# A change to a kernel

A Trainium2 kernel in raw Bass. Each change is traced through the code before it is run; then its result is given, and at the end why.

## The inputs

The reference program's inputs, by name, type and shape:

~~~text
dense_ctx: float32 [512, 16]
ids: int32 [512, 64]
tbl_0: float32 [1000, 16]
tbl_1: float32 [1250, 16]
tbl_2: float32 [125000, 16]
tbl_3: float32 [1000, 16]
tbl_4: float32 [12500, 16]
tbl_5: float32 [125000, 16]
tbl_6: float32 [1250, 16]
tbl_7: float32 [125000, 16]
tbl_8: float32 [125000, 16]
tbl_9: float32 [125000, 16]
tbl_10: float32 [12500, 16]
tbl_11: float32 [1000, 16]
tbl_12: float32 [125000, 16]
tbl_13: float32 [125000, 16]
tbl_14: float32 [125000, 16]
tbl_15: float32 [1000, 16]
tbl_16: float32 [12500, 16]
tbl_17: float32 [125000, 16]
tbl_18: float32 [1250, 16]
tbl_19: float32 [1250, 16]
tbl_20: float32 [1250, 16]
tbl_21: float32 [125000, 16]
tbl_22: float32 [1000, 16]
tbl_23: float32 [125000, 16]
tbl_24: float32 [125000, 16]
tbl_25: float32 [1250, 16]
tbl_26: float32 [125000, 16]
tbl_27: float32 [1250, 16]
tbl_28: float32 [1250, 16]
tbl_29: float32 [12500, 16]
tbl_30: float32 [12500, 16]
tbl_31: float32 [12500, 16]
tbl_32: float32 [12500, 16]
tbl_33: float32 [125000, 16]
tbl_34: float32 [12500, 16]
tbl_35: float32 [12500, 16]
tbl_36: float32 [1000, 16]
tbl_37: float32 [1250, 16]
tbl_38: float32 [1000, 16]
tbl_39: float32 [12500, 16]
tbl_40: float32 [1000, 16]
tbl_41: float32 [1250, 16]
tbl_42: float32 [1250, 16]
tbl_43: float32 [1000, 16]
tbl_44: float32 [1250, 16]
tbl_45: float32 [1250, 16]
tbl_46: float32 [12500, 16]
tbl_47: float32 [12500, 16]
tbl_48: float32 [1250, 16]
tbl_49: float32 [1000, 16]
tbl_50: float32 [1000, 16]
tbl_51: float32 [12500, 16]
tbl_52: float32 [12500, 16]
tbl_53: float32 [1000, 16]
tbl_54: float32 [1000, 16]
tbl_55: float32 [1000, 16]
tbl_56: float32 [1000, 16]
tbl_57: float32 [1250, 16]
tbl_58: float32 [1000, 16]
tbl_59: float32 [1000, 16]
tbl_60: float32 [1250, 16]
tbl_61: float32 [1250, 16]
tbl_62: float32 [1250, 16]
tbl_63: float32 [1250, 16]
W_top1: float32 [400, 512]
b_top1: float32 [512]
W_top2: float32 [512, 256]
b_top2: float32 [256]
W_top3: float32 [256, 1]
L0_rec_W0: float32 [128, 4096]
L0_rec_b0: float32 [128]
L0_rec_W1: float32 [128, 8192]
L0_rec_b1: float32 [128]
L0_rec_W2: float32 [128, 8192]
L0_rec_b2: float32 [128]
~~~

## The kernel

This version passes the check below. Parts that the changes do not touch are left out, as marked.

~~~python
from contextlib import ExitStack
import numpy as np
import concourse.bass as bass
from concourse import mybir
F32 = mybir.dt.float32
F32R = mybir.dt.float32r
I32 = mybir.dt.int32
ALU = mybir.AluOpType
ACT = mybir.ActivationFunctionType
AX = mybir.AxisListType
P = 128
BATCH, FIELDS, EMBED, HID, DENSE = 512, 64, 16, 128, 16
COLS = 512
CHUNK_B = COLS // EMBED
CHUNKS = BATCH // CHUNK_B
HALF_B = CHUNK_B // 2
SHIFTS = 8
PAIR_SHIFTS = 4
QUAD = 4
GROUP_B = P // EMBED
BLOCKS = CHUNK_B // GROUP_B
X0_ROWS = 3 * FIELDS
X1_ROWS = HID + SHIFTS
L2_GROUPS = SHIFTS * SHIFTS // QUAD // QUAD
GROUPS = 1 + L2_GROUPS
ALL_GROUPS = CHUNKS * GROUPS
SPLIT_UNITS = 3
L1_SPLIT = SPLIT_UNITS * QUAD
L2_SPLIT = L2_GROUPS * SPLIT_UNITS * QUAD
SPLIT_TILES = L1_SPLIT + L2_SPLIT
L1_PLAIN, L2_PLAIN = QUAD, L2_GROUPS * QUAD
Z_SLOT = {0: 0, 1: 1, 3: 2}
SPLIT_SLOT = {1: 0, 3: 1, 2: 2}
L1_PAIR = {1: 0, 0: 1, 2: 2, 3: 3}
COPIES = PAIR_SHIFTS + SHIFTS
LAND_SLOTS = 3
LANDED = 2 * 16
W2_PART = 16
F_BLOCK = 8
HALF_BLOCKS = FIELDS // F_BLOCK
GRAM_BLOCKS = 2 * HALF_BLOCKS
PLAIN_BLOCKS = W2_PART // F_BLOCK
TOP1, TOP2 = 512, 256
def is_plain(k):
    return k % HALF_BLOCKS < PLAIN_BLOCKS
def splits_before(k):
    return sum(not is_plain(n) for n in range(k))
class Chunk:
    def __init__(self, n, r):
        self.n, self.r = n, r
        self.par = r % 2
    def plus(self, k):
        return Chunk(self.n, self.r + k)
    def is_(self, number):
        return isinstance(self.n, int) and 2 * self.n + self.r == number
    def count(self, per_chunk, more=0):
        if isinstance(self.n, int):
            return per_chunk * (2 * self.n + self.r) + more
        return self.n * (2 * per_chunk) + (per_chunk * self.r + more)
    def turn(self, per_turn, more=0):
        if isinstance(self.n, int):
            return per_turn * (self.n + self.r // 2) + more
        return self.n * per_turn + (per_turn * (self.r // 2) + more)
class Group:
    def __init__(self, chunk, j, k=None):
        self.chunk, self.j, self.k = chunk, j, k
        self.is_first = chunk.is_(0) and j == -1
    def count(self, per_group, more=0):
        return self.chunk.count(GROUPS * per_group, per_group * (1 + self.j) + more)
    def copies(self, more=0):
        return self.chunk.count(COPIES, PAIR_SHIFTS + self.k + more)
    def land_slot(self, n):
        return (PAIR_SHIFTS + self.k + n) % LAND_SLOTS
    def landed(self, n):
        return self.chunk.count(LANDED * COPIES // LAND_SLOTS, LANDED * ((PAIR_SHIFTS + self.k + n) // LAND_SLOTS + 1))
def layer1_group(c):
    if c.is_(0):
        return Group(c, -1, -PAIR_SHIFTS)
    if c.is_(1):
        return Group(c.plus(-1), 0, 0)
    return Group(c.plus(-1), 2, 4)
def layer2_group(c, i):
    if c.is_(0):
        return Group(c, i + 1, PAIR_SHIFTS + 2 * i)
    if i < 2 or c.is_(CHUNKS - 1):
        return Group(c, i, 2 * i)
    return Group(c, i + 1, PAIR_SHIFTS + 2 * i)
def build(nc, ids, field_info, tables, dense, w0a, w0b, w0a_split, w0b_split, w1, w1_split, w2, bias, wt1, wt1d, bt1, wt2, bt2, wt3, ident, mask, out):
    x0_scratch = nc.dram_tensor("x0_scratch", (CHUNKS, X0_ROWS, COLS), F32, kind="Internal").ap()
    x1_scratch = nc.dram_tensor("x1_scratch", (CHUNKS, X1_ROWS, COLS), F32, kind="Internal").ap()
    gram_scratch = nc.dram_tensor("gram_scratch", (HID, 2 * CHUNKS, FIELDS, HALF_B), F32, kind="Internal").ap()
    with ExitStack() as ctx:
        def sb(name, shape, dt=F32):
            return ctx.enter_context(nc.sbuf_tensor(name, shape, dt))
        def ps(name, shape):
            return ctx.enter_context(nc.psum_tensor(name, shape, F32))
        def sem(name):
            return ctx.enter_context(nc.semaphore(name))
        def sb_twice(name, other, shape):
            with nc.sbuf_tensor(other, shape, F32) as whole:
                pass
            return ctx.enter_context(nc.sbuf_tensor(name, shape, F32R)), whole
# ... lines 103 to 116 left out
        emb = sb("emb", [P, 2, HALF_B * EMBED])
        x0_shift = sb("x0_shift", [P, 2, SHIFTS, COLS])
        land = sb("land", [P, LAND_SLOTS, COLS])
        z = sb("z", [P, len(Z_SLOT), QUAD, COLS])
        z_hi = sb("z_hi", [P, len(SPLIT_SLOT), QUAD, COLS], F32R)
        z_lo, z_lo_whole = sb_twice("z_lo", "z_lo_whole", [P, len(SPLIT_SLOT), QUAD, COLS])
        z_sq = sb("z_sq", [FIELDS, COLS])
        x1 = sb("x1", [P, COLS])
        x2 = sb("x2", [P, COLS])
        x2t = sb("x2t", [P, COLS])
        blocks = sb("blocks", [P, 2, GROUP_B, FIELDS])
        gram = sb("gram", [P, FIELDS, HALF_B])
# ... lines 129 to 134 left out
        w0b_stage = z_flat[:, L1_SPLIT * HID:(L1_SPLIT + L1_PLAIN + 1) * HID]
        wt1_sb, wt1d_sb = x0_shift[:, 0, 0:3, :], x0_shift[0:DENSE, 0, 3, :]
        dense_sb = emb[0:DENSE, :, :].rearrange("p a n -> p (a n)")
        w2_first = x0_shift[:, 0, 4:8, :].rearrange("p k (t o) -> p (k t) o", o=HID)
        w2_parts = [w2_first] + [w_whole[:, k * W2_PART:(k + 1) * W2_PART, :] for k in range(3)]
        def gram_view(b):
            return b.rearrange("p q (h n) -> p (q h) n", h=CHUNKS // QUAD).rearrange("p c (f b) -> p c f b", f=F_BLOCK)
        gram_buffers = [gram_view(b) for b in (z[:, 0], z[:, 1], z[:, 2], x0_shift[:, 1, 0:QUAD], x0_shift[:, 1, QUAD:])]
        GRAM_BUFFERS = len(gram_buffers)
        gram_hi, gram_lo = ([gram_view(b[:, slot]) for slot in range(len(SPLIT_SLOT))] for b in (z_hi, z_lo))
        GRAM_SLOTS = len(gram_hi)
        wt2_sb = land[:, 0:2, :].rearrange("p a (h n) -> p (a h) n", h=2)
        h1, h2, y_sb = z[:, 2], z_lo_whole[:, 2], z_sq[0:1, :]
        acc1 = ps("acc1", [P, COLS])
        acc2 = ps("acc2", [P, COLS])
        operand = [ps("operand_even", [P, COLS]), ps("operand_odd", [P, COLS])]
        z_ps = ps("z_ps", [P, 2, COLS])
        turn_gram_ps = ps("turn_gram_ps", [P, COLS])
        x0t_ps = ps("x0t_ps", [P, 2 * BLOCKS, FIELDS])
        ids_in, const_in, w0_in, w1_in, w1_split_in, top_in = (sem(s) for s in ("ids_in", "const_in", "w0_in", "w1_in", "w1_split_in", "top_in"))
# ... lines 155 to 162 left out
        gathered = [sem("gathered_even"), sem("gathered_odd")]
        x0_stored = [sem("x0_stored_even"), sem("x0_stored_odd")]
        x0_loaded = [sem("x0_loaded_even"), sem("x0_loaded_odd")]
        x0_rest_loaded = [sem("x0_rest_loaded_even"), sem("x0_rest_loaded_odd")]
        x1_stored, gram_stored = sem("x1_stored"), sem("gram_stored")
        landed = [sem(f"landed_{s}") for s in range(LAND_SLOTS)]
        copied, squared = sem("copied"), sem("squared")
        formed = sem("formed")
        halves_formed = sem("halves_formed")
        rounded = sem("rounded")
        halves_rounded = sem("halves_rounded")
# ... lines 174 to 176 left out
        half_used = sem("half_used")
        x2_turned, x0_turned, gram_done = (sem(s) for s in ("x2_turned", "x0_turned", "gram_done"))
        x1_ready, x2_ready, x2t_ready, gram_staged = (sem(s) for s in ("x1_ready", "x2_ready", "x2t_ready", "gram_staged"))
        sum1_ready, sum2_ready, sum3_ready, block_ready = (sem(s) for s in ("sum1_ready", "sum2_ready", "sum3_ready", "block_ready"))
        bias3_ready = sem("bias3_ready")
        gram_loaded = [sem(f"gram_loaded_{s}") for s in range(GRAM_BUFFERS)]
        gram_used, sp_passed = sem("gram_used"), sem("sp_passed")
        top1_done, top2_done, top3_done = sem("top1_done"), sem("top2_done"), sem("top3_done")
        h1_ready, h2_ready, y_ready, y_stored = sem("h1_ready"), sem("h2_ready"), sem("y_ready"), sem("y_stored")
        block = ctx.enter_context(nc.Block())
        @block.sync
        def _(sp):
            def at(*offsets):
                return [x if isinstance(x, int) else sp.compute_val(x) for x in offsets]
            def wait_all(*waits):
                for s, value in [(s, at(value)[0]) for s, value in waits]:
                    sp.wait_ge(s, value)
                sp.sem_inc(sp_passed, 1)
            sp.dma_start(ids_sb, ids).then_inc(ids_in, 16)
            sp.dma_start(info_sb[:, :], field_info).then_inc(ids_in, 16)
            sp.dma_start(w_whole[:, 0:L1_SPLIT, :], w0a_split).then_inc(w0_in, 16)
            sp.dma_start(w0b_split_stage, w0b_split).then_inc(w0_in, 16)
            sp.dma_start(w0_sb[:, :, :], w0a).then_inc(w0_in, 16)
            sp.dma_start(w0b_stage, w0b).then_inc(w0_in, 16)
            sp.dma_start(w_whole[:, L1_SPLIT:, :], w1_split).then_inc(w1_split_in, 16)
            for t, s in ((bias_sb, bias), (ident_sb, ident), (mask_sb, mask)):
                sp.dma_start(t[:, :], s).then_inc(const_in, 16)
            sp.dma_start(w1_sb[:, :, :], w1).then_inc(w1_in, 16)
            def store_x0(c):
                offsets = at(*(c.count(X0_ROWS * COLS, s * (COLS // 2)) for s in range(2)))
                wait_all((gathered[c.par], c.turn(16 * HALF_B, 16 * HALF_B)))
                for s in range(2):
                    src = emb[s * FIELDS:(s + 1) * FIELDS, c.par, :].rearrange("p (r n) -> p r n", r=1)
                    dst = bass.AP(x0_scratch.tensor, offsets[s],
                                  [[COLS, FIELDS], [FIELDS * COLS, 3], [1, COLS // 2]])
                    sp.dma_start(dst, src.to_broadcast([FIELDS, 3, COLS // 2])).then_inc(x0_stored[c.par], 16)
            def load_copies(c, first, end, loaded, *waits):
                offset, = at(c.count(X0_ROWS * COLS, first * SHIFTS * COLS))
                wait_all(*waits)
                sp.dma_start(x0_shift[:, c.par, first:end], bass.AP(
                    x0_scratch.tensor, offset,
                    [[COLS, P], [SHIFTS * COLS, end - first], [1, COLS]])).then_inc(loaded[c.par], 16)
            def load_x0(c):
                waits = [(x0_stored[c.par], c.turn(32, 32))]
                if not (c.is_(0) or c.is_(1)):
                    waits.append((halves_formed, Group(c.plus(-2), 4).count(2, 2)))
                load_copies(c, 1, 5, x0_loaded, *waits)
            def load_x0_rest(c):
                load_copies(c, 5, SHIFTS, x0_rest_loaded)
            def load_x0_base(c):
                if c.is_(0) or c.is_(1):
                    load_copies(c, 0, 1, x0_rest_loaded)
                else:
                    load_copies(c, 0, 1, x0_rest_loaded,
                                (x0_turned, c.count(1, -1)))
            def load_pair(c, m):
                g = layer1_group(c)
                offsets = at(*(c.count(X0_ROWS * COLS, (half * (FIELDS + PAIR_SHIFTS) + m) * COLS) for half in range(2)))
                slot = g.land_slot(m)
                waits = []
                if not (c.is_(0) and m < LAND_SLOTS):
                    waits.append((copied, g.copies(m - LAND_SLOTS + 1)))
                if m == LAND_SLOTS:
                    waits.append((squared, c.count(1, 1)))
                wait_all(*waits)
                for half in range(2):
                    sp.dma_start(land[half * FIELDS:(half + 1) * FIELDS, slot, :], bass.AP(
                        x0_scratch.tensor, offsets[half], [[COLS, FIELDS], [1, COLS]])).then_inc(landed[slot], 16)
            def store_x1(c):
                offsets = at(c.count(X1_ROWS * COLS), c.count(X1_ROWS * COLS, HID * COLS))
                wait_all((x1_ready, c.count(1, 1)))
                for offset, n in zip(offsets, (HID, SHIFTS)):
                    sp.dma_start(bass.AP(x1_scratch.tensor, offset, [[COLS, n], [1, COLS]]),
                                 x1[0:n, :]).then_inc(x1_stored, 16)
            def load_shift(c, i):
                g, n = layer2_group(c, i // 2), i % 2
                offset, = at(c.count(X1_ROWS * COLS, i * COLS))
                waits = [(copied, g.copies(n - LAND_SLOTS + 1))]
                if i == 0:
                    waits.append((x1_stored, c.count(32, 32)))
                wait_all(*waits)
                sp.dma_start(land[:, g.land_slot(n), :], bass.AP(
                    x1_scratch.tensor, offset, [[COLS, P], [1, COLS]])).then_inc(landed[g.land_slot(n)], LANDED)
            def store_gram(c, half):
                offset, = at(c.count(2 * FIELDS * HALF_B, half * FIELDS * HALF_B))
                wait_all((gram_staged, c.count(BLOCKS, 2 * half + 2)))
                sp.dma_start(bass.AP(gram_scratch.tensor, offset,
                                     [[2 * CHUNKS * FIELDS * HALF_B, HID], [1, FIELDS * HALF_B]]),
                             gram[:, :, :].rearrange("p f b -> p (f b)")).then_inc(gram_stored, 16)
            def round_(c, near_end=False):
                prev, nxt = c.plus(-1), c.plus(1)
                load_x0(nxt)
                load_x0_rest(nxt)
                load_pair(nxt, 0)
                load_pair(nxt, 1)
                load_x0_base(nxt)
                if not c.is_(1):
                    store_gram(c.plus(-2), 1)
                load_pair(nxt, 2)
                load_pair(nxt, 3)
                for i in range(4, SHIFTS):
                    load_shift(c, i)
                store_gram(prev, 0)
                store_x1(nxt)
                for i in range(LAND_SLOTS):
                    load_shift(nxt, i)
                load_shift(nxt, 3)
                if not near_end:
                    store_x0(c.plus(2))
            c0, c1 = Chunk(0, 0), Chunk(0, 1)
            store_x0(c0)
            sp.wait_ge(x0_stored[0], 32)
            load_pair(c0, 0)
            load_x0(c0)
            load_pair(c0, 1)
            load_pair(c0, 2)
            load_x0_rest(c0)
            load_x0_base(c0)
            load_pair(c0, 3)
            store_x0(c1)
            load_x0(c1)
            for m in range(PAIR_SHIFTS):
                load_pair(c1, m)
            load_x0_rest(c1)
            store_x1(c0)
            load_x0_base(c1)
            for i in range(5):
                load_shift(c0, i)
            store_x1(c1)
            for t, s in ((bt1_sb[:, :], bt1), (bt2_sb[:, :], bt2), (wt3_sb[:, :], wt3)):
                sp.dma_start(t, s).then_inc(top_in, 16)
            for i in range(5, SHIFTS):
                load_shift(c0, i)
            for i in range(4):
                load_shift(c1, i)
            store_x0(c0.plus(2))
            round_(c1)
            with sp.Fori(0, (CHUNKS - 4) // 2) as n:
                round_(Chunk(n, 2))
                round_(Chunk(n, 3))
            end = Chunk(0, CHUNKS - 1)
            round_(end.plus(-1), near_end=True)
            for par in range(2):
                sp.wait_ge(x0_stored[par], 16 * CHUNKS)
            sp.dma_start(dense_sb, dense).then_inc(top_in, 16)
            sp.wait_ge(halves_formed, Group(end.plus(-1), 4).count(2, 2))
            sp.wait_ge(x0_turned, CHUNKS - 1)
            sp.dma_start(wt1_sb, wt1).then_inc(top_in, 16)
            sp.dma_start(wt1d_sb, wt1d).then_inc(top_in, 16)
            sp.dma_start(w2_parts[0], w2[:, 0:W2_PART, :]).then_inc(w2_in[0], 16)
            def load_gram(k):
                half, fb = k // HALF_BLOCKS, k % HALF_BLOCKS
                sp.dma_start(gram_buffers[k % GRAM_BUFFERS].rearrange("p c f b -> p c (f b)"), bass.AP(
                    gram_scratch.tensor, (half * CHUNKS * FIELDS + fb * F_BLOCK) * HALF_B,
                    [[2 * CHUNKS * FIELDS * HALF_B, HID], [FIELDS * HALF_B, CHUNKS], [1, F_BLOCK * HALF_B]],
                )).then_inc(gram_loaded[k % GRAM_BUFFERS], 16)
            def reload_gram(k):
                old = k - GRAM_BUFFERS
                if is_plain(old):
                    sp.wait_ge(gram_used, old + 1)
                else:
                    sp.wait_ge(gram_split, splits_before(old) + 1)
                load_gram(k)
            def load_w2(part, groups_used):
                sp.wait_ge(used, Group(end, groups_used).count(4))
                sp.dma_start(w2_parts[part], w2[:, part * W2_PART:(part + 1) * W2_PART, :]).then_inc(w2_in[part], 16)
            for i in range(4, SHIFTS - 1):
                load_shift(end, i)
            store_gram(end.plus(-2), 1)
            load_shift(end, SHIFTS - 1)
            load_w2(1, 1)
            load_w2(2, 2)
            store_gram(end.plus(-1), 0)
            load_w2(3, 3)
            sp.wait_ge(copied, CHUNKS * COPIES)
# ... lines 352 to 354 left out
            load_gram(0)
            store_gram(end.plus(-1), 1)
            load_gram(1)
            load_gram(2)
            store_gram(end, 0)
            sp.wait_ge(x0_turned, CHUNKS)
            load_gram(3)
            load_gram(4)
# ... lines 363 to 374 left out
        def _(pool):
            def begin_gathers(c):
                pool.wait_ge(rows_copied, c.count(1, 1))
                pool.sem_inc(gather_begun, 1)
            def gather(c, js):
                for j in js:
                    pool.indirect_dma_start(
                        out=emb[:, c.par, j * EMBED:(j + 1) * EMBED], out_offset=None, in_=tables,
                        in_offset=bass.IndirectOffsetOnAxis(ap=rows_chunk[:, c.par, j:j + 1], axis=0),
                    ).then_inc(gathered[c.par], 16)
            def low_part(g, pos):
                slot = SPLIT_SLOT[pos]
                pool.wait_ge(rounded, g.count(2, (pos + 1) // 2))
                pool.tensor_tensor(z_lo[:, slot], z[:, Z_SLOT[pos]], z_hi[:, slot].bitcast(F32),
                                   ALU.subtract).then_inc(subtracted, 1)
            def round_(c, look_up=True, groups=GROUPS):
                done = 0
                for j in range(groups):
                    for pos in (1, 3):
                        low_part(Group(c, j), pos)
                        if look_up and done == 0:
                            begin_gathers(c.plus(2))
                        if look_up:
                            upto = -(-HALF_B * (2 * j + pos // 2 + 1) // (2 * groups))
                            gather(c.plus(2), range(done, upto))
                            done = upto
            for c in (Chunk(0, 0), Chunk(0, 1)):
# ... lines 402 to 410 left out
        def _(dve):
# ... lines 412 to 425 left out
            def split_weights(step, tiles):
                dve.wait_ge(w_rounded, step)
                dve.tensor_tensor(w_lo[:, tiles, :], w_whole[:, tiles, :], w_hi[:, tiles, :].bitcast(F32),
                                  ALU.subtract).then_inc(w_split, 1)
# ... lines 430 to 434 left out
            def times(bank, tiles, x0_tiles):
                return operand[bank][:, :].rearrange("p (q n) -> p q n", q=1).to_broadcast([P, tiles, COLS]), x0_tiles
            def form(g, pos, bank, x0_tiles):
                if not g.is_first:
                    if pos == 0:
                        dve.wait_ge(used, g.count(4, -3))
                    else:
                        dve.wait_ge(subtracted, g.count(2, -2 + (pos + 1) // 2))
                dve.tensor_tensor(z[:, Z_SLOT[pos]], *times(bank, QUAD, x0_tiles), ALU.mult).then_inc(formed, 1)
            def form_half(g, half, bank, x0_tiles):
                if not g.is_first or half:
                    dve.wait_ge(halves_split, g.count(2, half))
                dve.tensor_tensor(z_ps[:, :, :], *times(bank, 2, x0_tiles), ALU.mult).then_inc(halves_formed, 1)
            def split_half(g, half):
                dve.wait_ge(halves_rounded, g.count(2, half + 1))
                tiles = slice(2 * half, 2 * half + 2)
                dve.tensor_tensor(z_lo[:, SPLIT_SLOT[2], tiles], z_ps[:, :, :],
                                  z_hi[:, SPLIT_SLOT[2], tiles].bitcast(F32), ALU.subtract).then_inc(halves_split, 1)
            def layer1(c, pos, half=None):
                g, pair = layer1_group(c), L1_PAIR[pos]
                if half != 1:
                    dve.wait_ge(copied, g.copies(pair + 1))
                if pair == 0:
                    dve.wait_ge(x0_loaded[c.par], c.turn(16, 16))
                if half is None:
                    form(g, pos, pair % 2, x0_shift[:, c.par, 1:5])
                else:
                    form_half(g, half, pair % 2, x0_shift[:, c.par, 1 + 2 * half:3 + 2 * half])
            def layer2(c, i, pos, half=None):
                g = layer2_group(c, i)
                if pos in (1, 2) and half != 1:
                    dve.wait_ge(copied, g.copies(pos // 2 + 1))
                if i == 0 and pos == 1:
                    dve.wait_ge(x0_rest_loaded[c.par], c.turn(32, 32))
                tile = QUAD * (pos % 2)
                if half is None:
                    form(g, pos, pos // 2, x0_shift[:, c.par, tile:tile + QUAD])
                else:
                    form_half(g, half, pos // 2, x0_shift[:, c.par, tile + 2 * half:tile + 2 * half + 2])
            def form_block(c, b):
                if b == 0:
                    dve.wait_ge(x0_turned, c.count(1, 1))
                if not (c.is_(0) and b < 2):
                    dve.wait_ge(gram_done, c.count(BLOCKS, b - 1))
                dve.tensor_tensor(
                    blocks[:, b % 2], x0t_ps[:, b:b + 1, :].to_broadcast([P, GROUP_B, FIELDS]),
                    mask_sb[:, :].rearrange("p (b f) -> p b f", f=1).to_broadcast([P, GROUP_B, FIELDS]),
                    ALU.mult).then_inc(block_ready, 1)
            def sum1(c):
                dve.wait_ge(x1_ready, c.count(1, 1))
                dve.tensor_reduce(sums[:, 0, bass.ds(c.count(CHUNK_B), CHUNK_B)],
                                  x1[:, :].rearrange("p (b d) -> p b d", d=EMBED), AX.X, ALU.add).then_inc(sum1_ready, 1)
            def sum2(c):
                dve.wait_ge(x2_ready, c.count(1, 1))
                dve.tensor_reduce(sums[:, 1, bass.ds(c.count(CHUNK_B), CHUNK_B)],
                                  x2[:, :].rearrange("p (b d) -> p b d", d=EMBED), AX.X, ALU.add).then_inc(sum2_ready, 1)
            def layer2_middle(c, i):
                layer2(c, i, 2, half=0)
                layer2(c, i, 3)
                split_half(layer2_group(c, i), 0)
                layer2(c, i, 2, half=1)
            def layer1_middle(c):
                layer1(c, 2, half=0)
                layer1(c, 3)
                split_half(layer1_group(c), 0)
                layer1(c, 2, half=1)
            def round_(c):
                prev, nxt = c.plus(-1), c.plus(1)
                layer2_middle(c, 0)
                layer2(c, 1, 1)
                split_half(layer2_group(c, 0), 1)
                sum1(c)
                layer2(c, 1, 0)
                layer2_middle(c, 1)
                form_block(prev, 0)
                layer1(nxt, 1)
                split_half(layer2_group(c, 1), 1)
                sum2(prev)
                layer1(nxt, 0)
                form_block(prev, 1)
                layer1_middle(nxt)
                form_block(prev, 2)
                layer2(c, 2, 1)
                split_half(layer1_group(nxt), 1)
                layer2(c, 2, 0)
                layer2_middle(c, 2)
                layer2(c, 3, 1)
                split_half(layer2_group(c, 2), 1)
                layer2(c, 3, 0)
                layer2_middle(c, 3)
                form_block(prev, 3)
                layer2(nxt, 0, 1)
                split_half(layer2_group(c, 3), 1)
                layer2(nxt, 0, 0)
            c0, c1 = Chunk(0, 0), Chunk(0, 1)
            g0 = layer1_group(c0)
            layer1(c0, 1)
# ... lines 532 to 536 left out
            split_half(g0, 1)
            layer1(c1, 1)
            layer1(c1, 0)
            layer1_middle(c1)
            split_half(layer1_group(c1), 1)
            sum1(c0)
            layer2(c0, 0, 1)
            layer2(c0, 0, 0)
            for i in range(L2_GROUPS):
                layer2_middle(c0, i)
                after = (c0, i + 1) if i < L2_GROUPS - 1 else (c1, 0)
                layer2(*after, 1)
                split_half(layer2_group(c0, i), 1)
                layer2(*after, 0)
            round_(c1)
            with dve.Fori(0, (CHUNKS - 4) // 2) as n:
                round_(Chunk(n, 2))
                round_(Chunk(n, 3))
            end = Chunk(0, CHUNKS - 1)
            round_(end.plus(-1))
            prev = end.plus(-1)
            layer2_middle(end, 0)
            layer2(end, 1, 1)
# ... lines 560 to 578 left out
            form_block(end, 1)
            sum2(end)
            def split_w2(part):
                tiles = slice((part - 1) * W2_PART, part * W2_PART)
                dve.wait_ge(w2_rounded, part)
                dve.tensor_tensor(w_lo[:, tiles, :], w_whole[:, tiles, :], w_hi[:, tiles, :].bitcast(F32),
                                  ALU.subtract).then_inc(w2_split, 1)
            split_w2(1)
            form_block(end, 2)
            split_w2(2)
            form_block(end, 3)
            split_w2(3)
            for k in range(GRAM_BLOCKS):
                if not is_plain(k):
                    n = splits_before(k)
                    dve.wait_ge(gram_rounded, n + 1)
                    dve.tensor_tensor(gram_lo[n % GRAM_SLOTS], gram_buffers[k % GRAM_BUFFERS],
                                      gram_hi[n % GRAM_SLOTS].bitcast(F32), ALU.subtract).then_inc(gram_split, 1)
        @block.scalar
        def _(act):
            def to_bank(g, n, bank, released=None):
                slot = g.land_slot(n)
                act.wait_ge(landed[slot], g.landed(n))
                if released is not None:
                    act.wait_ge(*released)
                act.activation(operand[bank][:, :], land[:, slot, :], ACT.Copy).then_inc(copied, 1)
            def released_by_layer2(g, bank):
                return (formed, g.count(3, 2)) if bank == 0 else (halves_formed, g.count(2, 2))
            def released_by_layer1(g, bank):
                return (halves_formed, g.count(2, 2)) if bank == 0 else (formed, g.count(3, 3))
            def take_rows(c):
                if c.is_(0) or c.is_(2):
                    act.wait_ge(rows_ready, 1 if c.is_(0) else 2)
                if not (c.is_(0) or c.is_(1)):
                    act.wait_ge(x0_stored[c.par], c.turn(32))
                    act.sem_inc(rows_free, 1)
                act.activation(rows_chunk[:, c.par, :], rows[:, bass.ds(c.count(HALF_B), HALF_B)], ACT.Copy).then_inc(rows_copied, 1)
            def round_unit(g, pos):
                act.wait_ge(formed, g.count(3, pos))
                if not g.is_first:
                    act.wait_ge(used, g.count(4, pos - 3))
                act.activation(z_hi[:, SPLIT_SLOT[pos]], z[:, Z_SLOT[pos]], ACT.Copy).then_inc(rounded, 1)
            def round_half(g, half):
                act.wait_ge(halves_formed, g.count(2, half + 1))
                if not g.is_first:
                    if half == 0:
                        act.wait_ge(half_used, g.count(1))
                    else:
                        act.wait_ge(used, g.count(4, -1))
                act.activation(z_hi[:, SPLIT_SLOT[2], 2 * half:2 * half + 2], z_ps[:, :, :], ACT.Copy).then_inc(halves_rounded, 1)
            def square(c):
                if not c.is_(0):
                    act.wait_ge(used, layer1_group(c.plus(-1)).count(4, 1))
                act.activation(z_sq[:, :], land[0:FIELDS, layer1_group(c).land_slot(0), :], ACT.Square).then_inc(squared, 1)
            def take_x1(c):
                act.wait_ge(used, layer1_group(c).count(4, 4))
                if not c.is_(0):
                    act.wait_ge(x1_stored, c.count(32))
                    act.wait_ge(sum1_ready, c.count(1))
                act.activation(x1[:, :], acc1[:, :], ACT.Identity, bias=bias_sb[:, 0:1]).then_inc(x1_ready, 1)
            def take_x2(c):
                act.wait_ge(used, layer2_group(c, 3).count(4, 4))
                if not c.is_(0):
                    act.wait_ge(sum2_ready, c.count(1))
                    act.wait_ge(x2_turned, c.count(1))
                act.activation(x2[:, :], acc2[:, :], ACT.Identity, bias=bias_sb[:, 1:2]).then_inc(x2_ready, 1)
            def take_x2t(c):
                act.wait_ge(x2_turned, c.count(1, 1))
                if not c.is_(0):
                    act.wait_ge(gram_done, c.count(BLOCKS))
                act.activation(x2t[:, :], turn_gram_ps[:, :], ACT.Copy).then_inc(x2t_ready, 1)
            def take_gram(c, b):
                act.wait_ge(gram_done, c.count(BLOCKS, b + 1))
                if b % 2 == 0 and not (c.is_(0) and b == 0):
                    act.wait_ge(gram_stored, c.count(32, 16 * (b // 2)))
                act.activation(gram[:, :, b % 2 * GROUP_B:(b % 2 + 1) * GROUP_B].rearrange("p f b -> p b f"),
                               turn_gram_ps[:, :].rearrange("p (b f) -> p b f", f=FIELDS), ACT.Copy).then_inc(gram_staged, 1)
            def round_(c, look_up=True):
                prev, nxt = c.plus(-1), c.plus(1)
                a, b, m, d, e, f = (layer2_group(c, 0), layer2_group(c, 1), layer1_group(nxt),
                                    layer2_group(c, 2), layer2_group(c, 3), layer2_group(nxt, 0))
                to_bank(b, 0, 0, released_by_layer2(a, 0))
                if look_up:
                    take_rows(c.plus(2))
                round_half(a, 0)
                take_x2(prev)
                round_unit(a, 3)
                if not c.is_(1):
                    take_gram(c.plus(-2), 3)
                round_half(a, 1)
                to_bank(b, 1, 1, released_by_layer2(a, 1))
                round_unit(b, 1)
                to_bank(m, 0, 0, released_by_layer2(b, 0))
                round_half(b, 0)
                take_x2t(prev)
                round_unit(b, 3)
                square(nxt)
                round_half(b, 1)
                to_bank(m, 1, 1, released_by_layer2(b, 1))
                to_bank(m, 2, 0, (formed, m.count(3, 1)))
                round_unit(m, 1)
                to_bank(m, 3, 1, (formed, m.count(3, 2)))
                round_half(m, 0)
                take_gram(prev, 0)
                round_unit(m, 3)
                to_bank(d, 0, 0, released_by_layer1(m, 0))
                round_half(m, 1)
                to_bank(d, 1, 1, released_by_layer1(m, 1))
                round_unit(d, 1)
                to_bank(e, 0, 0, released_by_layer2(d, 0))
                round_half(d, 0)
                round_unit(d, 3)
                take_x1(nxt)
                take_gram(prev, 1)
                round_half(d, 1)
                to_bank(e, 1, 1, released_by_layer2(d, 1))
                round_unit(e, 1)
                round_half(e, 0)
                to_bank(f, 0, 0, released_by_layer2(e, 0))
                round_unit(e, 3)
                take_gram(prev, 2)
                round_half(e, 1)
                to_bank(f, 1, 1, released_by_layer2(e, 1))
                round_unit(f, 1)
            c0, c1 = Chunk(0, 0), Chunk(0, 1)
            g0, g1 = layer1_group(c0), layer1_group(c1)
            take_rows(c0)
            take_rows(c1)
            act.wait_ge(w0_summed, 1)
            act.activation(w_hi[:, 0:L1_SPLIT, :], w_whole[:, 0:L1_SPLIT, :], ACT.Copy).then_inc(w_rounded, 1)
            act.wait_ge(w1_split_in, 16)
            act.activation(w_hi[:, L1_SPLIT:, :], w_whole[:, L1_SPLIT:, :], ACT.Copy).then_inc(w_rounded, 1)
            to_bank(g0, 0, 0)
            to_bank(g0, 1, 1)
            square(c0)
            to_bank(g0, 2, 0, (formed, 1))
            round_unit(g0, 1)
            to_bank(g0, 3, 1, (formed, 2))
            round_half(g0, 0)
            round_unit(g0, 3)
            round_half(g0, 1)
            take_rows(c0.plus(2))
            to_bank(g1, 0, 0, released_by_layer1(g0, 0))
            to_bank(g1, 1, 1, released_by_layer1(g0, 1))
            square(c1)
            act.wait_ge(const_in, 48)
            to_bank(g1, 2, 0, (formed, g1.count(3, 1)))
            round_unit(g1, 1)
            take_x1(c0)
            to_bank(g1, 3, 1, (formed, g1.count(3, 2)))
            round_half(g1, 0)
            round_unit(g1, 3)
            round_half(g1, 1)
            first = layer2_group(c0, 0)
            to_bank(first, 0, 0, released_by_layer1(g1, 0))
            to_bank(first, 1, 1, released_by_layer1(g1, 1))
            round_unit(first, 1)
            for i in range(L2_GROUPS):
                g = layer2_group(c0, i)
                after = layer2_group(c0, i + 1) if i < L2_GROUPS - 1 else layer2_group(c1, 0)
                to_bank(after, 0, 0, released_by_layer2(g, 0))
                round_half(g, 0)
                round_unit(g, 3)
                if i == 0:
                    take_x1(c1)
                round_half(g, 1)
                to_bank(after, 1, 1, released_by_layer2(g, 1))
                round_unit(after, 1)
            round_(c1)
            with act.Fori(0, (CHUNKS - 4) // 2) as n:
                round_(Chunk(n, 2))
                round_(Chunk(n, 3))
            end = Chunk(0, CHUNKS - 1)
            prev = end.plus(-1)
            round_(prev, look_up=False)
            for i in range(L2_GROUPS):
                g = layer2_group(end, i)
                after = layer2_group(end, i + 1) if i < L2_GROUPS - 1 else None
                if after:
                    to_bank(after, 0, 0, released_by_layer2(g, 0))
# ... lines 759 to 766 left out
                if i == 0:
                    take_gram(end.plus(-2), 3)
                if i == 3:
                    take_gram(prev, 1)
# ... lines 771 to 777 left out
            def round_w2(part):
                tiles = slice((part - 1) * W2_PART, part * W2_PART)
                act.wait_ge(w2_in[part], 16)
                act.activation(w_hi[:, tiles, :], w_whole[:, tiles, :], ACT.Copy).then_inc(w2_rounded, 1)
            def round_gram(k):
                if is_plain(k):
                    return
                n = splits_before(k)
                act.wait_ge(gram_loaded[k % GRAM_BUFFERS], 16 * (k // GRAM_BUFFERS + 1))
                if n >= GRAM_SLOTS:
                    act.wait_ge(gram_used, 1 + [j for j in range(k) if not is_plain(j)][n - GRAM_SLOTS])
                act.activation(gram_hi[n % GRAM_SLOTS], gram_buffers[k % GRAM_BUFFERS], ACT.Copy).then_inc(gram_rounded, 1)
            round_w2(1)
# ... lines 791 to 812 left out
            act.activation(y_sb, acc2[0:1, :], ACT.Copy).then_inc(y_ready, 1)
        @block.tensor
        def _(pe):
            def float_unit(g, acc, weights, tile0, start=False):
                pe.wait_ge(formed, g.count(3, 2))
                for q in range(QUAD):
                    mm = pe.matmul(acc[:, :], weights[:, tile0 + q, :], z[:, Z_SLOT[0], q, :], start=start and q == 0, stop=False)
                mm.then_inc(used, 1)
            def split_tile(acc, tile, slot, q, stop):
                for n, (w, zz) in enumerate(((w_hi, z_hi), (w_hi, z_lo), (w_lo, z_hi))):
                    mm = pe.matmul(acc[:, :], w[:, tile, :], zz[:, slot, q, :], start=False, stop=stop and n == 2)
                return mm
            def split_unit(g, pos, acc, tile0, stop=False):
                pe.wait_ge(subtracted, g.count(2, (pos + 1) // 2))
                for q in range(QUAD):
                    mm = split_tile(acc, tile0 + q, SPLIT_SLOT[pos], q, stop and q == QUAD - 1)
                mm.then_inc(used, 1)
            def halves_unit(g, acc, tile0):
                for half, done in enumerate((half_used, used)):
                    pe.wait_ge(halves_split, g.count(2, half + 1))
                    for q in (2 * half, 2 * half + 1):
                        mm = split_tile(acc, tile0 + q, SPLIT_SLOT[2], q, False)
                    mm.then_inc(done, 1)
            def layer1(c):
                g = layer1_group(c)
                pe.wait_ge(squared, c.count(1, 1))
                if not c.is_(0):
                    pe.wait_ge(x1_ready, c.count(1))
                pe.matmul(acc1[:, :], w0_sb[0:FIELDS, L1_PLAIN, :], z_sq[:, :], start=True, stop=False)
                float_unit(g, acc1, w0_sb, 0)
                split_unit(g, 1, acc1, 0)
                halves_unit(g, acc1, QUAD)
                split_unit(g, 3, acc1, 2 * QUAD, stop=True)
            def layer2(c, i, positions):
                g = layer2_group(c, i)
                for pos in positions:
                    tile0 = L1_SPLIT + (SPLIT_UNITS * i + pos - 1) * QUAD
                    if pos == 0:
                        if i == 0 and not c.is_(0):
                            pe.wait_ge(x2_ready, c.count(1))
                        float_unit(g, acc2, w1_sb, QUAD * i, start=i == 0)
                    elif pos == 2:
                        halves_unit(g, acc2, tile0)
                    else:
                        if i == L2_GROUPS - 1 and pos == 3 and not c.is_(0):
                            pe.wait_ge(block_ready, c.count(BLOCKS))
                        split_unit(g, pos, acc2, tile0, stop=i == L2_GROUPS - 1 and pos == 3)
            def turn_x0(c):
                for b in range(BLOCKS):
                    t = pe.transpose(x0t_ps[:, b, :], x0_shift[0:FIELDS, c.par, 0, b * P:(b + 1) * P],
                                     ident_sb[0:FIELDS, 0:FIELDS])
                t.then_inc(x0_turned, 1)
            def turn_x2(c):
                if not c.is_(0):
                    pe.wait_ge(gram_staged, c.count(BLOCKS))
                pe.wait_ge(x2_ready, c.count(1, 1))
                for b in range(BLOCKS):
                    t = pe.transpose(turn_gram_ps[:, b * P:(b + 1) * P], x2[:, b * P:(b + 1) * P], ident_sb[:, :])
                t.then_inc(x2_turned, 1)
            def gram_of(c, b):
                if b == 0:
                    pe.wait_ge(x2t_ready, c.count(1, 1))
                else:
                    pe.wait_ge(gram_staged, c.count(BLOCKS, b))
                pe.wait_ge(block_ready, c.count(BLOCKS, b + 1))
                pe.matmul(turn_gram_ps[:, :], x2t[:, b * P:(b + 1) * P],
                          blocks[:, b % 2].rearrange("p b f -> p (b f)"), start=True, stop=True).then_inc(gram_done, 1)
            def round_(c, last=False):
                prev = c.plus(-1)
                layer2(c, 0, (0, 1))
                turn_x2(prev)
                layer2(c, 0, (2, 3))
                layer2(c, 1, (0,))
                gram_of(prev, 0)
                layer2(c, 1, (1, 2, 3))
                if not last:
                    layer1(c.plus(1))
                layer2(c, 2, (0,))
                gram_of(prev, 1)
                layer2(c, 2, (1, 2, 3))
                layer2(c, 3, (0,))
                gram_of(prev, 2)
                layer2(c, 3, (1, 2, 3))
                turn_x0(c)
                gram_of(prev, 3)
# ... lines 898 to 900 left out
            layer1(c0)
            layer1(c0.plus(1))
            pe.wait_ge(w1_in, 16)
            pe.wait_ge(w_split, 2)
# ... lines 905 to 907 left out
            turn_x0(c0)
            round_(c0.plus(1))
            with pe.Fori(0, (CHUNKS - 4) // 2) as n:
                round_(Chunk(n, 2))
                round_(Chunk(n, 3))
            end = Chunk(0, CHUNKS - 1)
            round_(end.plus(-1))
            round_(end, last=True)
            top_banks = (acc1[:, :], operand[0][:, :], operand[1][:, :], z_ps[:, 0, :])
            def top1_begin(m):
                pe.matmul(top_banks[m], wt1d_sb[:, m * P:(m + 1) * P], dense_sb, start=True, stop=False)
                pe.matmul(top_banks[m], wt1_sb[:, 0, m * P:(m + 1) * P], sums[:, 0, :], start=False, stop=False)
# ... lines 920 to 923 left out
            def layer3(k):
                half, fb = k // HALF_BLOCKS, k % HALF_BLOCKS
                acc = z_ps[:, 1, half * half_b:(half + 1) * half_b]
                first, last = fb == 0, fb == HALF_BLOCKS - 1
                if is_plain(k):
                    pe.wait_ge(gram_loaded[k % GRAM_BUFFERS], 16 * (k // GRAM_BUFFERS + 1))
# ... lines 930 to 976 left out
def shift_rows():
    p, i, k = np.meshgrid(np.arange(P), np.arange(SHIFTS), np.arange(SHIFTS), indexing="ij")
    return ((p + i) % HID) * FIELDS + (p + SHIFTS * k) % FIELDS
def pair_fields():
    p, m, k = np.meshgrid(np.arange(P), np.arange(PAIR_SHIFTS), np.arange(1, 5), indexing="ij")
    f = (p + m + PAIR_SHIFTS * (p >= FIELDS)) % FIELDS
    g = (p + SHIFTS * k) % FIELDS
    return f.reshape(P, 16), g.reshape(P, 16)
def kernel(**inputs):
# ... lines 986 to 991 left out
    info = np.tile(np.stack([sizes, sizes - 1, first_row], axis=1), (2, 1)).astype(np.float32)
# ... lines 993 to 1019 left out
    aps = {k: nc.dram_tensor(f"in_{k}", v.shape, mybir.dt.from_np(v.dtype), kind="ExternalInput").ap()
           for k, v in arrays.items()}
    out = nc.dram_tensor("out_y", (BATCH, 1), F32, kind="ExternalOutput").ap()
# ... lines 1023 to 1026 left out
~~~

## The check

Each version is built for the chip and then run in the instruction-level simulator with its race detector on. The run must end, and the outputs must be finite and agree with the reference within bounds. A version can fail by a data race, a semaphore race, a deadlock, NaN or inf, wrong values, a read of memory that it has not written, or a refusal by the build. The simulator fills memory that was never written with NaN and refuses most reads of bytes that still belong to an earlier tile. The race detector takes semaphore waits and drains, with what follows from them, as order. Queue order serves between TensorE's matmuls and transposes, except in the row-tile case below; on another engine it does not order a compute instruction's write after an earlier compute instruction's read, whatever the distance. It also counts as data races, when nothing orders them, two engines on one PSUM bank and 32-partition quadrant, reads included; two matmuls from different row tiles of one tiling mode into one bank and quadrant; and two Pool instructions in which different Q7 cores both read or both write the same 16 partitions, the cores being counted from each operand's start partition. A wait on an engine's compute instruction covers its earlier compute instructions. Most reads of SBUF or PSUM bytes last written under another tensor's name are refused, padding included.

## Change 1, to the kernel above

~~~diff
--- before.py
+++ after.py
@@ -210,25 +210,6 @@
                     dst = bass.AP(x0_scratch.tensor, offsets[s],
                                   [[COLS, FIELDS], [FIELDS * COLS, 3], [1, COLS // 2]])
                     sp.dma_start(dst, src.to_broadcast([FIELDS, 3, COLS // 2])).then_inc(x0_stored[c.par], 16)
-            def load_copies(c, first, end, loaded, *waits):
-                offset, = at(c.count(X0_ROWS * COLS, first * SHIFTS * COLS))
-                wait_all(*waits)
-                sp.dma_start(x0_shift[:, c.par, first:end], bass.AP(
-                    x0_scratch.tensor, offset,
-                    [[COLS, P], [SHIFTS * COLS, end - first], [1, COLS]])).then_inc(loaded[c.par], 16)
-            def load_x0(c):
-                waits = [(x0_stored[c.par], c.turn(32, 32))]
-                if not (c.is_(0) or c.is_(1)):
-                    waits.append((halves_formed, Group(c.plus(-2), 4).count(2, 2)))
-                load_copies(c, 1, 5, x0_loaded, *waits)
-            def load_x0_rest(c):
-                load_copies(c, 5, SHIFTS, x0_rest_loaded)
-            def load_x0_base(c):
-                if c.is_(0) or c.is_(1):
-                    load_copies(c, 0, 1, x0_rest_loaded)
-                else:
-                    load_copies(c, 0, 1, x0_rest_loaded,
-                                (x0_turned, c.count(1, -1)))
             def load_pair(c, m):
                 g = layer1_group(c)
                 offsets = at(*(c.count(X0_ROWS * COLS, (half * (FIELDS + PAIR_SHIFTS) + m) * COLS) for half in range(2)))
@@ -265,11 +246,8 @@
                              gram[:, :, :].rearrange("p f b -> p (f b)")).then_inc(gram_stored, 16)
             def round_(c, near_end=False):
                 prev, nxt = c.plus(-1), c.plus(1)
-                load_x0(nxt)
-                load_x0_rest(nxt)
                 load_pair(nxt, 0)
                 load_pair(nxt, 1)
-                load_x0_base(nxt)
                 if not c.is_(1):
                     store_gram(c.plus(-2), 1)
                 load_pair(nxt, 2)
@@ -287,19 +265,13 @@
             store_x0(c0)
             sp.wait_ge(x0_stored[0], 32)
             load_pair(c0, 0)
-            load_x0(c0)
             load_pair(c0, 1)
             load_pair(c0, 2)
-            load_x0_rest(c0)
-            load_x0_base(c0)
             load_pair(c0, 3)
             store_x0(c1)
-            load_x0(c1)
             for m in range(PAIR_SHIFTS):
                 load_pair(c1, m)
-            load_x0_rest(c1)
             store_x1(c0)
-            load_x0_base(c1)
             for i in range(5):
                 load_shift(c0, i)
             store_x1(c1)
@@ -606,6 +578,22 @@
                 return (formed, g.count(3, 2)) if bank == 0 else (halves_formed, g.count(2, 2))
             def released_by_layer1(g, bank):
                 return (halves_formed, g.count(2, 2)) if bank == 0 else (formed, g.count(3, 3))
+            def load_copies(c, first, end, loaded):
+                offset = c.count(X0_ROWS * COLS, first * SHIFTS * COLS)
+                offset = offset if isinstance(offset, int) else act.compute_val(offset)
+                act.dma_start(x0_shift[:, c.par, first:end], bass.AP(
+                    x0_scratch.tensor, offset,
+                    [[COLS, P], [SHIFTS * COLS, end - first], [1, COLS]])).then_inc(loaded[c.par], 16)
+            def load_x0(c):
+                act.wait_ge(x0_stored[c.par], c.turn(32, 32))
+                if not (c.is_(0) or c.is_(1)):
+                    act.wait_ge(halves_formed, Group(c.plus(-2), 4).count(2, 2))
+                load_copies(c, 1, 5, x0_loaded)
+                load_copies(c, 5, SHIFTS, x0_rest_loaded)
+            def load_x0_base(c):
+                if not (c.is_(0) or c.is_(1)):
+                    act.wait_ge(x0_turned, c.count(1, -1))
+                load_copies(c, 0, 1, x0_rest_loaded)
             def take_rows(c):
                 if c.is_(0) or c.is_(2):
                     act.wait_ge(rows_ready, 1 if c.is_(0) else 2)
@@ -661,6 +649,7 @@
                 if look_up:
                     take_rows(c.plus(2))
                 round_half(a, 0)
+                load_x0(nxt)
                 take_x2(prev)
                 round_unit(a, 3)
                 if not c.is_(1):
@@ -673,6 +662,7 @@
                 take_x2t(prev)
                 round_unit(b, 3)
                 square(nxt)
+                load_x0_base(nxt)
                 round_half(b, 1)
                 to_bank(m, 1, 1, released_by_layer2(b, 1))
                 to_bank(m, 2, 0, (formed, m.count(3, 1)))
@@ -708,6 +698,8 @@
             act.activation(w_hi[:, 0:L1_SPLIT, :], w_whole[:, 0:L1_SPLIT, :], ACT.Copy).then_inc(w_rounded, 1)
             act.wait_ge(w1_split_in, 16)
             act.activation(w_hi[:, L1_SPLIT:, :], w_whole[:, L1_SPLIT:, :], ACT.Copy).then_inc(w_rounded, 1)
+            load_x0(c0)
+            load_x0_base(c0)
             to_bank(g0, 0, 0)
             to_bank(g0, 1, 1)
             square(c0)
@@ -718,6 +710,8 @@
             round_unit(g0, 3)
             round_half(g0, 1)
             take_rows(c0.plus(2))
+            load_x0(c1)
+            load_x0_base(c1)
             to_bank(g1, 0, 0, released_by_layer1(g0, 0))
             to_bank(g1, 1, 1, released_by_layer1(g0, 1))
             square(c1)
~~~

### Trace

1. The hunks in order, without judgement.
   - SP definitions: `load_copies`, `load_x0`, `load_x0_rest` and `load_x0_base` go. With them go the SP waits on `x0_stored[par]`, `halves_formed` and `x0_turned`, and their `sp_passed` increments.
   - SP `round_`: the loads of `x0_shift` for `nxt` go; `load_pair(nxt, 0..3)` stays.
   - SP prologue: the same loads for c0 and c1 go. `sp.wait_ge(x0_stored[0], 32)` stays.
   - ACT definitions: `load_copies`, `load_x0` (now tiles 1:5 and 5:8) and `load_x0_base` are added. They touch `x0_shift`, `x0_scratch`, `x0_loaded` and `x0_rest_loaded`.
   - ACT `round_`: `load_x0(nxt)` comes after `round_half(a, 0)`, and `load_x0_base(nxt)` after `square(nxt)`.
   - ACT prologue: the c0 loads come before `to_bank(g0, 0, 0)`, and the c1 loads before `to_bank(g1, 0, 0, ...)`.

2. Constants. CHUNK_B = 512/16 = 32, CHUNKS = 16, L2_GROUPS = 4, GROUPS = 5, COPIES = 12 and LAND_SLOTS = 3. `store_x0` puts two DMAs of 16 on `x0_stored[c.par]`, so one chunk adds 32 to its parity. These DMAs write `x0_scratch` in DRAM.

3. Is a DMA legal on the ACT queue? The Trainium skill's DMA page lists plain DMAs from ACT as HWDGE. The access pattern and destination slice are those of the removed lines, and the dtypes agree. The offset is an int for a fixed chunk or `act.compute_val(offset)` in the loop. Nothing printed refuses it.

4. Can the added ACT waits block the prologue? `load_x0(c0)` waits `x0_stored[0] >= 32`. SP issues `store_x0(c0)` first, and its gathers need `rows_copied >= 1`, which `take_rows(c0)` gives before the new line. `load_x0(c1)` waits `x0_stored[1] >= 32`. SP reaches `store_x0(c1)` after `load_pair(c0, 3)`, which needs `copied >= 1` and `squared >= 1`. Both come from ACT lines ahead of the wait. The gathers of c1 need `rows_copied >= 2`, also given earlier by `take_rows(c1)`. No cycle appears there.

5. And in the rounds? In `round_(c1)`, `load_x0(nxt)` for chunk 2 waits `halves_formed >= Group(c0, 4).count(2, 2)` = 2·5 + 2 = 12. The preceding `round_half(a, 0)` waits for 10 + 2·1 + 1 = 13, so 12 is already reached. The store of chunk 2 is issued by SP before its `round_(c1)`; its last preceding `load_shift(c1, 3)` needs `copied >= 12 + 4 + 2 - 1` = 17. The first copy of group b is number 19, so 17 is reached earlier. `load_x0_base` for chunk 2 waits `x0_turned >= 1`, from `turn_x0(c0)` ahead of the PE's `round_(c1)`. The same spacing holds for a loop trip and for `nxt = end`. Deadlock is not indicated.

6. Do the readers of `x0_shift` keep their order? DVE waits `x0_loaded[c.par]` at `c.turn(16, 16)` and `x0_rest_loaded[c.par]` at `c.turn(32, 32)`. The increments per chunk are still 16 and 32. The overwrites of tiles 1:8 are held by `halves_formed`, and those of tile 0 by `x0_turned`. The moved loads keep both waits, so this part closes.

7. Which other SP instructions relied on the removed waits? `load_pair` reads DRAM through `x0_scratch.tensor`, `[[COLS, FIELDS], [1, COLS]]`. Its own waits are `copied` and, at `m == LAND_SLOTS`, `squared`. It has no wait on `x0_stored`. For c0 the kept line `sp.wait_ge(x0_stored[0], 32)` covers it. For later chunks the removed `load_x0` supplied `(x0_stored[c.par], c.turn(32, 32))` on SP, ahead of `load_pair` in program order.

8. First affected trip, chunk 1. SP now runs `store_x0(c1)` and then `load_pair(c1, 0)`. `layer1_group(c1)` is Group(c0, 0, 0). The wait is `g.copies(0 - 3 + 1)` = 4 + 0 - 2 = 2, so `copied >= 2`. For m = 1 it is 3, for m = 2 it is 4, and for m = 3 it is 5.

9. Could the ACT wait on `x0_stored[1]` reach SP through `copied`? Copies 1 to 4 are the four `to_bank(g0, ...)` calls, all ahead of `load_x0(c1)` on ACT. Only copy 5, `to_bank(g1, 0, 0, ...)`, follows it. So m = 3 is ordered, while m = 0, 1 and 2 carry nothing about the store of chunk 1.

10. Could `wait_all((gathered[c.par], ...))` or the shared SP queue order them? The `gathered` wait precedes the store's issue, not its completion. The DMA page says that two DMAs on one engine and queue are not ordered, and that a dependent DMA needs a wait on the first one's completion semaphore. The later `sp.wait_ge(x0_stored[par], 16 * CHUNKS)` is far after. The store and the load address the same bytes: `c.count(X0_ROWS * COLS, ...)` is chunk 1's base for both. The read can therefore overtake the write.

11. A loop trip, round c with nxt = c + 1. SP's previous round ended in `store_x0` of this nxt. The group is Group(c, 2, 4), so m = 0 waits for 12c + 6, reached in the previous ACT round. Then m = 1 waits for 12c + 7, which is `to_bank(b, 0, 0, ...)`, ahead of `load_x0(nxt)` on ACT. m = 2, at 12c + 8 (`to_bank(b, 1, 1, ...)`), is the first that follows the ACT wait. Two loads per trip remain unordered too, down to nxt = end.

12. `sp_passed` is incremented fewer times. No printed line waits on it, and lines 352 to 354 and 363 to 374 are left out, so no conclusion is drawn from it. The omitted parts of layer3 concern the end of the kernel, after the finding.

13. Weighing. The missing order between `store_x0(c1)` and `load_pair(c1, 0)` is certain on every schedule and is met in the prologue. On a chip the early read could also fetch unwritten DRAM bytes, but that depends on timing, whereas the unordered pair does not. Forecast: the race detector reports a DRAM data race on `x0_scratch`, chunk 1, before any other fault.

Verdict before the run: it fails with a data race (chance of passing: 4 in 100).

### Result

The version failed with a data race.

~~~text
RaceCondition: Single-core race (core 0)
READ(x0_scratch) without proper synchronization with prior op WRITE(x0_scratch) that updates x0_stored_odd to 16, but this READ only waited on x0_stored_odd >= 0. Both are SDMA packets (numbered per (queue, engine) ring, over the whole run, in the order their producers registered them): prior is packets on HWDGE queue of SP (qSPDynamicHW) engines 0,1,2,3,4,5,6,7,8,9,10,11,12,13,14,15 (#21 on engine 0); current is packets on HWDGE queue of SP (qSPDynamicHW) engines 0,1,2,3,4,5,6,7,8,9,10,11,12,13,14,15 (#23 on engine 0): same ring (engine 0), but no packet from #21 up to (not including) #23 car [cut]
Prior Instruction I-84 :  SP DMACopy out=[dt.float32@x0_scratch_set+98304:[[512, 64], [32768, 3], [1, 256]]] in=[dt.float32@emb_set+256:[[512, 64], [0, 3], [1, 256]]] queue=qSPDynamicHW mode=Copy oob_is_err=True cce_op=AluOpType.bypass single_packet=False ant_dge_precooked=False  update:S[x0_stored_odd]+=16
Current Instruction I-88 :  SP DMACopy out=[dt.float32@land_set+512:[[1536, 64], [1, 512]]] in=[dt.float32@x0_scratch_set+98304:[[512, 64], [1, 512]]] queue=qSPDynamicHW mode=Copy oob_is_err=True cce_op=AluOpType.bypass single_packet=False ant_dge_precooked=False  update:S[landed_1]+=16
~~~

## Trying a fix

Steps 7 to 9 found this fault. I-84 is `store_x0(c1)`, which updates `x0_stored_odd`; I-88 is `load_pair(c1, 0)`, which reads at base 98304 after waiting for only 0. SP needs its own `x0_stored` wait; inside `load_pair` it also serves every round.

~~~diff
--- before.py
+++ after.py
@@ -218,4 +218,6 @@
                 if not (c.is_(0) and m < LAND_SLOTS):
                     waits.append((copied, g.copies(m - LAND_SLOTS + 1)))
+                if m == 0:
+                    waits.append((x0_stored[c.par], c.turn(32, 32)))
                 if m == LAND_SLOTS:
                     waits.append((squared, c.count(1, 1)))
~~~

Both stores of a chunk must now land before its first pair load; m = 1 to 3 follow on SP. The count equals the one removed, and SP waits at the same place, so no new cycle is seen. The next increments come from a store issued after this wait. Four computed values already occur at m = 3. The remaining risk is a fault hidden in the moved ACT loads or a left-out use of `sp_passed`; passing is likely. Chance of passing: 88 in 100.

The patched version passed the check.

The run confirms the cause: with SP waiting on `x0_stored` at m == 0, the check passes and the moved loads stay on ACT; nothing was run on a chip. The patch cures the fault and orders the later rounds too, though no run tested those alone. It gives up one thing: SP again stops for each chunk's store, as before the change. For c0 the kept `sp.wait_ge(x0_stored[0], 32)` is now redundant.

## Why change 1 failed

Before the change, `load_x0` stood ahead of the unguarded pair loads on SP, and its wait for `c.turn(32, 32)` protected them as well as its own load; for chunk 0 the kept explicit wait does so. The Trainium skill's DMA page gives the rule: sharing a queue does not order a DMA that reads what an earlier one wrote, so it needs a wait on the earlier one's completion semaphore. A chip could therefore read stale or unwritten bytes; not run.

The trace in hindsight. Steps 7 to 10 decided it, and they hold. Step 11 also recounts: 12c + 6, 12c + 7 and 12c + 8 for m = 0, 1 and 2, so the first two pairs of later rounds were open too; no message shows them, and the patched version covers them by the same wait. Its pass, with the ACT loads kept, bears out steps 3 to 6 for the simulator. Step 12 left `sp_passed` open because of omitted lines; the pass shows no fault from it.

To carry over. When a DMA and its semaphore wait move from one issuing engine to another, check each later instruction on the old engine that reads or writes bytes which the wait guarded: it may have relied on that wait, and sharing a queue with the producer does not order a DMA after the producer's write.
